# A change to a kernel

A Trainium2 kernel in Tile. Each change is traced through the code before it is run; then its result is given, and at the end why.

## The inputs

From the reference program:

~~~python
kernel_name = 'mk_macaron_d2_jaxref_r8_e0b0c8'
~~~

The reference program's inputs, by name, type and shape:

~~~text
L0_attn_x: float32 [4, 512, 128]
L0_attn_wq: float32 [128, 128]
L0_attn_wk: float32 [128, 128]
L0_attn_wv: float32 [128, 128]
L0_attn_out_w: float32 [128, 128]
L0_attn_out_b: float32 [128]
L0_ffn_q_node_w: float32 [15, 128]
L0_ffn_q_node_b: float32 [15]
L0_ffn_q_w1: float32 [16, 128, 64]
L0_ffn_q_b1: float32 [16, 64]
L0_ffn_q_w2: float32 [16, 64, 128]
L0_ffn_q_b2: float32 [16, 128]
L0_ffn_k_node_w: float32 [15, 128]
L0_ffn_k_node_b: float32 [15]
L0_ffn_k_w1: float32 [16, 128, 64]
L0_ffn_k_b1: float32 [16, 64]
L0_ffn_k_w2: float32 [16, 64, 128]
L0_ffn_k_b2: float32 [16, 128]
L0_ffn_v_node_w: float32 [15, 128]
L0_ffn_v_node_b: float32 [15]
L0_ffn_v_w1: float32 [16, 128, 64]
L0_ffn_v_b1: float32 [16, 64]
L0_ffn_v_w2: float32 [16, 64, 128]
L0_ffn_v_b2: float32 [16, 128]
L1_attn_norm_w: float32 [128]
L1_attn_W_in: float32 [128, 512]
L1_attn_conv_w: float32 [256, 4]
L1_attn_conv_b: float32 [256]
L1_attn_W_x: float32 [256, 96]
L1_attn_W_dt: float32 [64, 256]
L1_attn_b_dt: float32 [256]
L1_attn_A_log: float32 [256, 16]
L1_attn_D: float32 [256]
L1_attn_W_out: float32 [256, 128]
L1_ffn_gate_w: float32 [8, 128]
L1_ffn_gate_bias: float32 [8]
L1_ffn_w1: float32 [8, 256, 128]
L1_ffn_w2: float32 [8, 128, 256]
L1_ffn_w3: float32 [8, 256, 128]
L1_ffn_sw1: float32 [256, 128]
L1_ffn_sw2: float32 [128, 256]
L1_ffn_sw3: float32 [256, 128]
~~~

## The kernel

This version passes the check below. Parts that the changes do not touch are left out, as marked.

~~~python
from contextlib import ExitStack
from functools import partial
from itertools import cycle
import ml_dtypes
import numpy as np
import concourse.bacc as bacc
import concourse.bass as bass
import concourse.tile as tile
from concourse import mybir
from concourse._compat import with_exitstack
from concourse.bass import ts
from concourse.bass_utils import run_bass_kernel_spmd
F32 = mybir.dt.float32
# ... lines 14 to 20 left out
P = 128
B, S, D = 4, 512, 128
NT = S // P
# ... lines 24 to 31 left out
TIMES = dict(
# ... lines 33 to 50 left out
    consts=(361.2, 362.2),
    s0=(374.7, 417.7, 419.7, 505.7),
    s1=(474.9, 519.2, 521.2, 607.2),
    s2=(562.0, 605.0, 607.0, 692.9),
    s3=(653.8, 696.7, 698.7, 785.6),
    f0=(609.5, 623.7, 634.6, 687.6),
    f1=(685.4, 699.6, 705.3, 758.3),
    f2=(709.0, 723.2, 729.8, 797.5),
    f3=(766.3, 780.5, 787.5, 846.6),
)
HEAD_LAG = 0.39
HEADS, HD = 16, 8
# ... lines 63 to 76 stand in the diff
BUFS = {
# ... lines 78 to 91 stand in the diff
    const = ctx.enter_context(tc.tile_pool(name="const", bufs=1))
    wp = ctx.enter_context(tc.tile_pool(name="work", bufs=1))
    psum = ctx.enter_context(tc.tile_pool(name="psum", bufs=None, space=bass.MemoryType.PSUM))
    def bank(role):
        return psum.tile([P, S], F32, tag=role, name=role, bufs=BANKS[role])
    scratch = const.tile([P, SCRATCH], F32, tag="scratch", name="scratch")
    turns, taken_of = {}, [0]
    def tiny(shape, tag, bufs=2):
        n = int(np.prod(shape[1:]))
        if tag not in turns:
            first = taken_of[0]
            taken_of[0] += bufs * n
            assert taken_of[0] <= SCRATCH
            turns[tag] = cycle([scratch[:, first + n * i : first + n * i + n] for i in range(bufs)])
        out = next(turns[tag])
        if len(shape) == 2:
            return out
        names = "abcd"[: len(shape) - 1]
        sizes = dict(zip(names, shape[1:]))
        return out.rearrange(f"p ({' '.join(names)}) -> p {' '.join(names)}", **sizes)
    def work(role, shape=(S,), dtype=F32):
        return wp.tile([P, *shape], dtype, tag=role, name=role, bufs=BUFS[role])
    def load(name, engine, dtype=F32):
        src = t[name]
        dst = const.tile(list(src.shape), dtype, tag=f"c_{name}", name=f"c_{name}")
        engine.dma_start(out=dst, in_=src)
        return dst
    def move(out, in_):
        nc.sync.dma_start(out=out.bitcast(F32), in_=in_.bitcast(F32))
    def flat(a):
        return a if len(a.shape) == 2 else a.rearrange("p a b -> p (a b)")
    def split(hi, lo, src, by=None):
        nc.scalar.copy(hi, src)
        (by or nc.gpsimd).tensor_sub(lo, src, hi)
    def load_split(name, src, shape, alloc_hi, alloc_lo, engine, by=None):
        raw = work("stage", shape)
        engine.dma_start(out=raw, in_=src)
        split(alloc_hi, alloc_lo, raw, by)
        return raw
    def mm3(ps, lhs, rhs, start=True, stop=True):
        (lh, ll), (rh, rl) = lhs, rhs
        nc.tensor.matmul(ps, lhsT=lh, rhs=rl, start=start, stop=False)
        nc.tensor.matmul(ps, lhsT=ll, rhs=rh, start=False, stop=False)
        nc.tensor.matmul(ps, lhsT=lh, rhs=rh, start=False, stop=stop)
    kept = const.tile([P, KEPT], F32, tag="kept", name="kept")
    cut = 0
    def keep(n):
        nonlocal cut
        cut += n
        assert cut <= KEPT
        return kept[:, cut - n : cut]
    rows = keep(B * S).rearrange("p (b n d) -> p b n d", b=B, n=NT)
    x = [rows[:, b] for b in range(B)]
    nc.sync.dma_start(out=x[0], in_=t["x"][0].rearrange("(n p) d -> p n d", p=P))
    small = keep(t["small"].shape[1])
    nc.sync.dma_start(out=small, in_=t["small"])
    rounded = const.tile([P, (2 + TREES) * D + 2 * EXPERTS], F32R, tag="rounded", name="rounded")
    nodes = rounded[:, :D], rounded[:, D : 2 * D]
    fb2 = rounded[:, 2 * D : (2 + TREES) * D].rearrange("p (k d) -> p k d", k=TREES)
    gate_w = rounded[:, -2 * EXPERTS : -EXPERTS], rounded[:, -EXPERTS:]
    load_split("nodes", t["nodes"], [P], *nodes, nc.scalar)
    whole = keep((3 * P + S) // 2).bitcast(BF16)
    nc.scalar.dma_start(out=whole, in_=t["whole"])
    leafpath, ident_h, future_t = (whole[:, ts(k, P)] for k in range(3))
    future = whole[:, 3 * P :]
    at = {}
    col = 0
    for name, n in SMALL:
        at[name] = small[:, col : col + n]
        col += n
    ident = at["ident"]
    def split_tree(k):
        by = nc.vector if k == 0 else None
        hi, lo = work("ring", [NCH * P], F32R), work("ring", [NCH * P], F32R)
        load_split("fff_w1", t[f"fff_w1_{k}"], [NCH * P], hi, lo, nc.sync, by)
        for part, src in enumerate((hi, lo)):
            move(t["tree_parts"][:, k, part, :], src)
        return (hi, lo), second_weights(k)
    def second_weights(k):
# ... lines 171 to 173 left out
    def second_bias(k, raw):
# ... lines 175 to 177 left out
        ps = bank("tree_tr")[:, :D]
        for c in range(NCH):
            nc.tensor.matmul(
                ps, lhsT=b1[:, c, :], rhs=raw[:, c, :], start=(c == 0), stop=(c == NCH - 1)
            )
        nc.vector.tensor_add(b2, b2, ps)
        nc.scalar.copy(fb2[:, k, :], b2)
# ... lines 185 to 190 left out
    def late_loads():
        nonlocal rope, aw, out_w, out_b
        table = const.tile([P, 2 * S + 2 * D], F32, tag="table", name="table")
        rope = table[:, : 2 * S].rearrange("p (k s) -> p k s", k=2)
# ... lines 195 to 197 left out
        for k, (hi, lo) in enumerate(aw):
            load_split("attn_w", t[f"attn_w{k}"], [D], hi, lo, nc.sync)
        out_w, out_b = table[:, 2 * S : 2 * S + D], table[:, 2 * S + D :]
        nc.sync.dma_start(out=table[:, 2 * S :], in_=t["out_wb"])
        yield
    neg_b1 = keep(TREES * NCH)
    nc.vector.tensor_scalar_mul(neg_b1, at["fff_b1"], -1.0)
    def inverse_root(out, v):
        shape = list(out.shape)
        y, s = (tiny(shape, f"{r}_{shape[1]}", 4) for r in ("root", "step"))
        nc.vector.tensor_scalar(
            y.bitcast(I32), v.bitcast(I32), -0.5, float(0x5F3759DF), ALU.mult, ALU.add
        )
        for k in range(3):
            nc.vector.tensor_mul(s, y, y)
            nc.vector.scalar_tensor_tensor(s, s, -0.5, v, ALU.mult, ALU.mult)
            nc.vector.scalar_tensor_tensor(out if k == 2 else y, s, 1.5, y, ALU.add, ALU.mult)
    def stats(b, square=False):
        st = tiny([P, NT, 6], "bn", 4)
        mv = tiny([P, NT, 2], "mv", 4)
# ... lines 218 to 222 left out
        var, rstd, shift = (tiny([P, n, NT], f"{r}_{n}", 4) for r in ("var", "rstd", "shift"))
        nc.vector.tensor_scalar_add(var[:, 0, :], mv[:, :, 1], EPS)
        if square:
            nc.vector.scalar_tensor_tensor(
                var[:, 1, :], var[:, 0, :], EPS, mv[:, :, 1], ALU.mult, ALU.add
            )
        inverse_root(rstd, var)
        mean = mv[:, :, 0].unsqueeze(1).to_broadcast([P, n, NT])
        nc.vector.scalar_tensor_tensor(shift, mean, -1.0, rstd, ALU.mult, ALU.mult)
        return [(rstd[:, k, :], shift[:, k, :]) for k in range(n)]
    def layer_norm(b, rstd, shift, on_act=False, role="ln"):
        ln = work(role)
        for i in range(NT):
            out, by, to = ln[:, ts(i, P)], rstd[:, i : i + 1], shift[:, i : i + 1]
            if on_act:
                nc.scalar.activation(out, x[b][:, i, :], AF.Identity, scale=by, bias=to)
            else:
                nc.gpsimd.tensor_scalar(out, x[b][:, i, :], by, to, ALU.mult, ALU.add)
        return ln
    def transposed(src, role):
        ps = bank(role)
        for i in range(NT):
            nc.tensor.transpose(ps[:, ts(i, P)], src[:, ts(i, P)], ident)
        return ps
    def features(src, role, scale=None):
        ps = transposed(src, role)
        hi, lo = work("xh", dtype=F32R), work("xl", dtype=F32R)
        if scale is None:
            nc.scalar.copy(hi, ps)
            nc.vector.tensor_sub(lo, ps, hi)
        else:
            nc.scalar.mul(hi, ps, scale)
            nc.vector.scalar_tensor_tensor(lo, ps, scale, hi, ALU.mult, ALU.subtract)
        return hi, lo
    def fetch_tree(k):
        w = []
        for m in range(2):
            w.append(work("ring", [NCH * P], F32R))
            move(w[m], t["tree_parts"][:, k, m, :])
        return tuple(w), second_weights(k)
    def tree_prep(b, st):
        ln = layer_norm(b, *stats(b)[0], st.call == 0)
        yield
        st.xn = xn = features(ln, "tree_tr")
        yield
        ps = bank("tree_tr")
        mm3(ps, nodes, xn)
        bits = work("bits", dtype=BF16)
        nc.vector.tensor_scalar(bits, ps, at["node_b"], 0.0, ALU.add, ALU.is_ge)
        yield
        ps = bank("tree_tr")
        nc.tensor.matmul(ps, lhsT=leafpath, rhs=bits, start=True, stop=True)
        taken = work("taken", dtype=U8)[:ALL_LEAVES]
        nc.vector.tensor_scalar(taken, ps[:ALL_LEAVES], 0.0, None, ALU.is_equal)
        rows = t["fff_taken"][st.call]
        nc.sync.dma_start(out=rows, in_=taken)
        st.masks = []
        for k in range(TREES):
            mask = work("mask", (NCH, S), U8)
            pairs = rows[k * LEAVES : (k + 1) * LEAVES].rearrange("(c l) s -> l c s", l=2)
            for m in range(2):
                nc.sync.dma_start(
                    out=mask[m * LEAF_W : (m + 1) * LEAF_W],
                    in_=pairs[m : m + 1].to_broadcast([LEAF_W, NCH, S]),
                )
            st.masks.append(mask)
        st.sel = work("sel", dtype=F32R)
        nc.vector.tensor_scalar(st.sel, ps, 0.0, None, ALU.is_equal)
    def tree_main(b, st):
        xn = st.xn
        weights = [fetch_tree(0) if st.call else tree_parts[0]]
        pairs = work("tree_q", (2, S), F32R), work("tree_k", (2, S), F32R)
        st.qk = [(m[:, 0, :], m[:, 1, :]) for m in pairs]
# ... lines 296 to 298 left out
        def first(n):
            k, c = divmod(n, NCH)
            if c == 0:
                if k + 1 < TREES:
                    if st.call:
                        weights.append(fetch_tree(k + 1))
                    else:
                        weights.append(split_tree(k + 1))
            if c == 4 and k and not st.call:
                second_bias(k, weights[k][1])
            ps = bank("start" if st.call == 0 and n < NCH and n % 2 else "tree_mm")
            mm3(ps, [m[:, ts(c, P)] for m in weights[k][0]], xn)
            full = work("full")
            nc.vector.scalar_tensor_tensor(
                full, ps, neg_b1[:, n : n + 1], st.masks[k][:, c, :], ALU.max, ALU.mult
            )
            return full
        def second(n, h):
            k, c = divmod(n, NCH)
            if c == 0:
                accs[k] = bank("tree_acc")
            acc = accs[k]
            nc.tensor.matmul(acc, lhsT=weights[k][1][:, c, :], rhs=h, start=(c == 0), stop=False)
            if c < NCH - 1:
                return
            nc.tensor.matmul(acc, lhsT=fb2[:, k, :], rhs=st.sel, start=False, stop=True)
            if k < 2:
                q = st.qk[k]
                scale = D**-0.5 if k == 0 else 1.0
                nc.scalar.mul(q[0], acc, scale)
                nc.vector.scalar_tensor_tensor(q[1], acc, scale, q[0], ALU.mult, ALU.subtract)
            else:
                st.vf = work("vf")
                nc.scalar.copy(st.vf, acc)
        later = Later(LAG)
        for n in range(TREES * NCH):
            h = first(n)
            later.step()
            later.add(partial(second, n, h))
            yield
        while later.queue:
            later.step()
            if later.queue:
                yield
    def tree_attention(b, st):
        v = work("v")
        (nc.scalar.copy if BY["v"] == "act" else nc.vector.tensor_copy)(v, transposed(st.vf, "tree_tr"))
        yield
        den, nmx = tiny([P, NT], "den"), tiny([P, NT], "nmx")
        probs = {}
        def score(i):
            ps = bank("attend")
            mm3(ps, [m[:, ts(i, P)] for m in st.qk[0]], st.qk[1])
            nc.vector.tensor_reduce(nmx[:, i : i + 1], ps, AX.X, ALU.max, negate=True)
            probs[i] = work("p")
            nc.scalar.activation(
                probs[i], ps, AF.Exp, bias=nmx[:, i : i + 1], accum_out=den[:, i : i + 1]
            )
        def turn(i):
            ps = transposed(probs[i], "attend")
            probs[i] = work("pT")
            (nc.vector.tensor_copy if i % 2 and BY["turn"] == "dve" else nc.scalar.copy)(probs[i], ps)
        def mix(i):
            out = bank("attend")[:, :D]
            for j in range(NT):
                nc.tensor.matmul(
                    out,
                    lhsT=probs[i][:, ts(j, P)],
                    rhs=v[:, ts(j, P)],
# ... lines 368 to 370 left out
            half = tiny([P, 1], "half")
            nc.vector.reciprocal(half, den[:, i : i + 1])
            nc.vector.tensor_scalar_mul(half, half, 0.5)
            nc.vector.scalar_tensor_tensor(
                x[b][:, i, :], out, half, x[b][:, i, :], ALU.mult, ALU.add
            )
        for step in range(NT + 2):
            for lag, f in enumerate((score, turn, mix)):
                if 0 <= step - lag < NT:
                    f(step - lag)
                    if step < NT + 1:
# ... lines 382 to 396 stand in the diff
        for m in range(2):
# ... lines 398 to 405 stand in the diff
        xn = features(ln, "head_tr")
        yield
        parts = work("head_q", (2, S), F32R), work("head_k", (2, S), F32R)
        for k in range(2):
            r = [work("rot"), work("rot")]
            for m in range(2):
                ps = bank("head_tr")
                mm3(ps, aw[2 * k + m], xn)
                nc.vector.tensor_mul(r[m], ps, rope[:, m, :])
                yield
            nc.gpsimd.tensor_add(r[0], r[0], r[1])
            scale = HD**-0.5 if k == 0 else 1.0
            hi, lo = parts[k][:, 0, :], parts[k][:, 1, :]
            nc.scalar.mul(hi, r[0], scale)
            nc.vector.scalar_tensor_tensor(lo, r[0], scale, hi, ALU.mult, ALU.subtract)
        ps = bank("head_tr")
        for i in range(NT):
            mm3(ps[:, ts(i, P)], [m[:, ts(i, P)] for m in xn], aw[4])
        nc.scalar.copy(
            by_head[:, b % 2, :, :, :HD], ps.rearrange("p (n h d) -> p n h d", n=NT, h=HEADS)
# ... lines 426 to 499 stand in the diff
        mixed = []
        def take():
            mixed.append(work("mixed"))
            nc.scalar.copy(mixed[0], acc)
        def turn():
# ... lines 505 to 547 stand in the diff
        yield
        oT = work("oT")
        nc.scalar.copy(oT, transposed(st.o, "head_tr"))
        yield
        ps = bank("head_tr")
        for i in range(NT):
            nc.tensor.matmul(ps[:, ts(i, P)], lhsT=oT[:, ts(i, P)], rhs=out_w, start=True, stop=True)
        nc.vector.tensor_add(flat(x[b]), flat(x[b]), ps)
    def split_experts():
        nonlocal lower
        load_split("gate_w", t["gate_w"], [EXPERTS], *gate_w, nc.sync)
        lower = keep(EXPERTS * EXPERTS).rearrange("p (a b) -> p a b", a=EXPERTS)
        nc.sync.dma_start(out=lower, in_=t["lower"])
        for e in range(EXPERTS + 1):
            w = work("moe_w", (2, 2 * INTER), F32R)
            load_split("moe", t["moe_w13"][:, e, :], [2 * INTER], w[:, 0, :], w[:, 1, :], nc.sync)
            move(t["moe_parts"][:, e], w)
            yield
    def fetch_expert(e):
# ... lines 567 to 572 left out
        move(w, t["moe_parts"][:, e])
        return w, w2
    def expert_prep(b, st):
        ln = layer_norm(b, *stats(b)[0], True)
        yield
        st.xn = xn = features(ln, "moe_tr")
        yield
        E = EXPERTS
        ps = bank("moe_tr")
        mm3(ps[:E], gate_w, xn)
        lgT = work("lgT")
        nc.scalar.copy(lgT[:E], ps[:E])
        yield
        ps = bank("moe_tr")
        for i in range(NT):
            nc.tensor.transpose(ps[:, ts(i, E)], lgT[:E, ts(i, P)], ident[:E, :E])
        lg = ps[:, : NT * E].rearrange("p (n e) -> p n e", e=E)
        def g(name, shape):
            return tiny([P, *shape], f"g_{name}", 1)
        top, tot = g("top", [NT]), g("tot", [NT])
        ex, sc, bi, rank = (g(n, [NT, E]) for n in ("ex", "sc", "bi", "rank"))
        st.comb = tiny([P, NT, E], "comb")
        gt, eq = g("gt", [NT, E, E]), g("eq", [NT, E, E])
        def over(a):
            return a.unsqueeze(2).to_broadcast([P, NT, E])
        nc.vector.tensor_reduce(top, lg, AX.X, ALU.max)
        nc.vector.tensor_sub(ex, lg, over(top))
        nc.scalar.activation(ex, ex, AF.Exp)
        nc.vector.tensor_reduce(tot, ex, AX.X, ALU.add)
        nc.vector.reciprocal(tot, tot)
        nc.vector.tensor_mul(sc, ex, over(tot))
        nc.vector.tensor_add(bi, sc, at["gate_b"].unsqueeze(1).to_broadcast([P, NT, E]))
        other = bi.unsqueeze(2).to_broadcast([P, NT, E, E])
        own = bi.unsqueeze(3).to_broadcast([P, NT, E, E])
        nc.vector.tensor_tensor(gt, other, own, ALU.is_gt)
        nc.vector.tensor_tensor(eq, other, own, ALU.is_equal)
        nc.vector.tensor_mul(eq, eq, lower.unsqueeze(1).to_broadcast([P, NT, E, E]))
        nc.vector.tensor_add(gt, gt, eq)
        nc.vector.tensor_reduce(rank, gt, AX.X, ALU.add)
        nc.vector.tensor_scalar(rank, rank, 1.5, 0.25, ALU.is_lt, ALU.mult)
        nc.vector.tensor_mul(st.comb, rank, sc)
        yield
    def expert_main(b, st, last):
        xn = st.xn
        weights = [fetch_expert(e) for e in range(AHEAD)]
        def first(e, c):
            w13 = [weights[e][0][:, k, :] for k in range(2)]
            ps1, ps3 = bank("moe_1"), bank("moe_3")
            mm3(ps1, [m[:, ts(c, P)] for m in w13], xn)
            mm3(ps3, [m[:, ts(2 + c, P)] for m in w13], xn)
            u = work(f"u{c}")
            nc.scalar.activation(u, ps1, AF.Tanh, scale=0.5)
            nc.vector.scalar_tensor_tensor(u, u, 1.0, ps1, ALU.add, ALU.mult)
            if (2 * e + c) % POOL_E[0] < POOL_E[1]:
                v = work("v3")
                nc.scalar.copy(v, ps3)
# ... lines 629 to 632 left out
        def second(e, h):
            w2 = weights[e - e % 4][1]
            acc = bank("moe_acc")
            for i in range(NT):
                for c in range(2):
                    nc.tensor.matmul(
                        acc[:, ts(i, P)],
                        lhsT=h[c][:, ts(i, P)],
# ... lines 641 to 644 left out
            if e < EXPERTS:
                y = work("y")
                for i in range(NT):
                    nc.scalar.mul(y[:, ts(i, P)], acc[:, ts(i, P)], st.comb[:, i, e : e + 1])
                nc.gpsimd.tensor_add(flat(x[b]), flat(x[b]), y)
            else:
                nc.vector.scalar_tensor_tensor(
                    flat(x[b]), acc, 0.25, flat(x[b]), ALU.mult, ALU.add
                )
        later = Later(LAG_EXPERT)
        for e in range(EXPERTS + 1):
            if e + AHEAD < EXPERTS + 1:
                weights.append(fetch_expert(e + AHEAD))
            h = []
            for c in range(2):
                h.append(first(e, c))
                later.step()
                yield
            later.add(partial(second, e, h))
        while later.queue:
            later.step()
            if later.queue:
                yield
        if last:
            store(b)
    def state_consts():
# ... lines 671 to 673 left out
        w_dt = flat(all_w[:, 4:6, :])
# ... lines 675 to 678 left out
        A = keep(2 * NST)
        nc.scalar.activation(A, at["A_log"], AF.Exp)
        nc.vector.tensor_scalar_mul(A, A, -1.0)
        taps = keep(10)
        nc.vector.tensor_scalar_mul(taps, at["conv"], 0.5)
        nc.vector.tensor_scalar_mul(w_out, w_out, 0.5)
        return A, taps
    def state_prep(b, st, consts):
        _, taps = consts()
# ... lines 688 to 690 left out
        nc.gpsimd.tensor_add(flat(x[b]), flat(x[b]), ln)
        yield
        xn = features(hid, "state", at["norm_w"])
        yield
        xs, sz = work("xs", (2, S)), work("sz", (2, S))
        st.xs, st.sz = xs, sz
        for c in range(2):
            ps = bank("state")
            mm3(ps, [m[:, ts(c, P)] for m in w_in], xn)
            tap = taps[:, c * 4 : c * 4 + 4]
            cv = work("conv")
            if BY["conv"] == "act":
                nc.scalar.activation(cv, ps, AF.Identity, scale=tap[:, 3:4], bias=taps[:, 8 + c : 9 + c])
            else:
                nc.vector.tensor_scalar(cv, ps, tap[:, 3:4], taps[:, 8 + c : 9 + c], ALU.mult, ALU.add)
            for k in range(1, 4):
                nc.vector.scalar_tensor_tensor(
                    cv[:, k:], ps[:, : S - k], tap[:, 3 - k : 4 - k], cv[:, k:], ALU.mult, ALU.add
                )
            nc.scalar.activation(xs[:, c, :], cv, AF.Tanh)
            nc.vector.scalar_tensor_tensor(xs[:, c, :], xs[:, c, :], 1.0, cv, ALU.add, ALU.mult)
            yield
        for c in range(2):
            ps = bank("state")
            mm3(ps, [m[:, ts(2 + c, P)] for m in w_in], xn)
            nc.scalar.activation(sz[:, c, :], ps, AF.Tanh, scale=0.5)
            nc.vector.scalar_tensor_tensor(sz[:, c, :], sz[:, c, :], 1.0, ps, ALU.add, ALU.mult)
            yield
        ps = bank("state")
# ... lines 720 to 722 left out
        nc.scalar.copy(xd, ps)
        yield
        st.bcs = bcs = work("bcs", (GROUPS, 2, S))
        rows = t["bc_rows"][b]
        nc.sync.dma_start(out=rows.rearrange("n k s -> (n k) s"), in_=xd[RANK : RANK + 2 * NST])
        for q in range(GROUPS):
            src = rows[q * OF_GROUP : (q + 1) * OF_GROUP]
            nc.sync.dma_start(
                out=bcs[:, q], in_=src.unsqueeze(0).to_broadcast([CH, OF_GROUP, 2, S])
            )
        yield
        u, e = work("dt", (2, S)), work("dtx", (2, S))
        pos = work("pos", (2, S))
        for c in range(2):
            ps = bank("state")
            nc.tensor.matmul(ps, lhsT=w_dt[:, ts(c, P)], rhs=xd, start=True, stop=True)
            b_dt = at["b_dt"][:, c : c + 1]
            nc.scalar.activation(e[:, c, :], ps, AF.Abs, bias=b_dt)
            if BY["pos"] == "act":
                nc.scalar.activation(pos[:, c, :], ps, AF.Relu, bias=b_dt)
            else:
                nc.vector.tensor_scalar(pos[:, c, :], ps, b_dt, 0.0, ALU.add, ALU.max)
            yield
        nc.scalar.activation(e, e, AF.Exp, scale=-1.0)
        if BY["one"] == "act":
            nc.scalar.add(u, e, 1.0)
# ... lines 749 to 752 left out
        nc.gpsimd.tensor_sub(pos, pos, e)
        by = nc.gpsimd if BY["plus"] == "pool" else nc.vector
        for c in range(2):
            by.tensor_add(u[:, c, :], u[:, c, :], pos[:, c, :])
        dt, dtx = u, e
        nc.gpsimd.tensor_mul(dtx, dt, xs)
        yield
        for c in range(2):
            for m, src in enumerate((dt, dtx)):
                nc.sync.dma_start(out=t["state_rows"][b, c, m], in_=src[:, c, :])
        yield
    def spread(out, rows):
        nc.sync.dma_start(out=out, in_=rows.unsqueeze(1).to_broadcast([CH, OF_GROUP, S]))
    def state_main(b, st, consts):
        A = consts()[0]
        xs, sz, bcs = st.xs, st.sz, st.bcs
        accs = {}
        def sums(c, q, hs):
            if q == 0:
                accs[c] = bank("state_acc")
# ... lines 773 to 780 left out
        def close(c):
            nc.vector.scalar_tensor_tensor(
                xs[:, c, :], xs[:, c, :], at["D"][:, c : c + 1], accs[c], ALU.mult, ALU.add
            )
            nc.gpsimd.tensor_mul(xs[:, c, :], xs[:, c, :], sz[:, c, :])
        later = Later(LAG_STATE)
        for c in range(2):
            dt, dtx = work("dts", (4, S)), work("dtxs", (4, S))
            rows = t["state_rows"][b, c].rearrange("m (g r) s -> m g r s", r=CH)
            for g in range(4):
                for m, to in enumerate((dt, dtx)):
                    spread(to[:, g, :], rows[m, g])
            for q in range(GROUPS):
                hs = []
                for g in range(4):
                    k = (4 * c + g) * GROUPS + q
                    dA, h = bank("decay"), work("states")
                    hs.append(h)
                    nc.scalar.activation(dA, dt[:, g, :], AF.Exp, scale=A[:, k : k + 1])
                    nc.vector.tensor_mul(h, dtx[:, g, :], bcs[:, q, 0, :])
                    nc.vector.tensor_tensor_scan(h, dA, h, 0.0, ALU.mult, ALU.add)
                    nc.gpsimd.tensor_mul(h, h, bcs[:, q, 1, :])
                    later.step()
                    yield
                later.add(partial(sums, c, q, hs))
                if q == GROUPS - 1:
                    later.add(partial(close, c))
        while later.queue:
            later.step()
            yield
        ps = bank("state_tr")
        for i in range(NT):
            for c in range(2):
                nc.tensor.matmul(
                    ps[:, ts(i, P)],
                    lhsT=xs[:, c, ts(i, P)],
# ... lines 817 to 820 left out
        nc.vector.tensor_add(flat(x[b]), flat(x[b]), ps)
# ... lines 822 to 825 left out
    def job(start, end, steps, gen, *after):
        jobs.append(Job(start, end, steps, gen, after))
        return jobs[-1]
    def once(f):
        made = []
        def get():
            if not made:
                made.append(f())
            return made[0]
        return get
    def early(f):
        f()
        yield
    heads, states = once(head_consts), once(state_consts)
    done = [None] * B
    def needs(*a):
        return [j for j in a if j is not None]
    def add_tree(name):
        b, (p0, p1, m0, m1, a0, a1) = int(name[1]), TIMES[name]
        st = State()
        st.call = next(calls)
# ... lines 847 to 872 stand in the diff
        b, (p0, p1, m0, m1) = int(name[1]), TIMES[name]
        st = State()
        p = job(p0, p1, 4, expert_prep(b, st), *needs(done[b]))
        steps = 2 * (EXPERTS + 1) + LAG_EXPERT
        done[b] = job(m0, m1, steps, expert_main(b, st, name[0] == "f"), p)
    def add_state(name):
        b, (p0, p1, m0, m1) = int(name[1]), TIMES[name]
        st = State()
        p = job(p0, p1, 13, state_prep(b, st, states), *needs(done[b]))
        done[b] = job(m0, m1, 33 + LAG_STATE, state_main(b, st, states), p)
    job(*TIMES["loads"], 1, late_loads())
    if stages > 2:
        job(*TIMES["split"], EXPERTS + 1, split_experts())
    if stages > 4:
        job(*TIMES["consts"], 1, early(states))
    layers = dict(T=add_tree, h=add_head, t=add_tree, e=add_expert, s=add_state, f=add_expert)
    for layer, add in list(layers.items())[:stages]:
        for name in sorted((n for n in TIMES if n[0] == layer and n[1:].isdigit()), key=lambda n: TIMES[n][0]):
            add(name)
# ... lines 892 to 900 left out
class Later:
    def __init__(self, lag):
        self.lag, self.queue = lag, []
    def add(self, call, more=0):
        self.queue.append([self.lag + more, call])
# ... lines 906 to 915 left out
        self.start, self.end, self.steps, self.gen, self.after = start, end, steps, gen, after
# ... lines 917 to 920 left out
        for a in self.after:
            while not a.done:
                a.step()
        try:
            next(self.gen)
        except StopIteration:
            self.done = True
        self.k += 1
SMALL = [
    ("ident", P),
    ("node_b", 1),
# ... lines 932 to 938 stand in the diff
    ("D", 2),
]
def _head_rows():
    rows = []
    for u in range(2):
        for j in range(4):
            for d in range(HD):
                for g in range(2):
                    rows.append((u * HALF + 2 * j + g) * HD + d)
    return np.array(rows)
def _rounded(v):
    m, e = np.frexp(np.asarray(v, np.float64))
    return np.ldexp(np.rint(m * 4096) / 4096, e)
def _constants():
    f = np.float32
    leafpath = np.zeros((P, P), f)
    leafpath[CONST_ROW, ALL_LEAVES:LEAF_LO] = 1.0
    leafpath[CONST_ROW, LEAF_LO + ALL_LEAVES :] = 1.0
    for k in range(TREES):
        for leaf in range(LEAVES):
            node = 0
            for d in range(DEPTH):
                right = leaf >> (DEPTH - 1 - d) & 1
                for base in (0, LEAF_LO):
                    leafpath[k * NODES + node, base + k * LEAVES + leaf] += -1.0 if right else 1.0
                    leafpath[CONST_ROW, base + k * LEAVES + leaf] += right
                node = 2 * node + 1 + right
    rows = _head_rows()
    half = D // 2
    freqs = f(1.0) / f(10000.0) ** (np.arange(half, dtype=f) / f(half))
    ang = freqs[:, None] * np.arange(S, dtype=f)[None, :]
# ... lines 970 to 992 stand in the diff
    for p in range(P):
        gather[p, p // OF_GROUP] = 1.0
    return {
        "whole": np.concatenate(
            [leafpath, np.eye(P, dtype=f), k_after_q.T, np.zeros((P, S - P), f), k_after_q], axis=1
        ).astype(ml_dtypes.bfloat16),
        "rope": rope.astype(f),
        "q_bias": q_bias.astype(f),
# ... lines 1001 to 1007 stand in the diff
        out = np.zeros((rows, cols), f)
        out[: m.shape[0], : m.shape[1]] = m
# ... lines 1010 to 1016 stand in the diff
    fb2 = np.zeros((P, TREES, D), f)
    for k in range(TREES):
        arrays[f"fff_w1_{k}"] = fff["w1"][k].transpose(1, 0, 2).reshape(D, LEAVES * LEAF_W)
        arrays[f"fff_w2_{k}"] = by_chunk(fff["w2"][k].reshape(LEAVES * LEAF_W, D))
        for base in (0, LEAF_LO):
            fb2[base + k * LEAVES : base + (k + 1) * LEAVES, k] = fff["b2"][k]
    arrays["fff_b2"] = fb2
    b1 = np.zeros((NCH, TREES, 2, LEAF_W, P), f)
    for k in range(TREES):
        for leaf in range(LEAVES):
            for base in (0, LEAF_LO):
                b1[leaf // 2, k, leaf % 2, :, base + k * LEAVES + leaf] = fff["b1"][k][leaf]
    arrays["fff_b1"] = b1.transpose(2, 3, 1, 0, 4).reshape(P, TREES * NCH, P)
    rows = _head_rows()
    for k, n in enumerate(("wq", "wk")):
        w = a[f"L0_attn_{n}"]
        arrays[f"attn_w{2 * k}"] = w[rows].T
        arrays[f"attn_w{2 * k + 1}"] = w[(rows + D // 2) % D].T
    arrays["attn_w4"] = a["L0_attn_wv"].T
    out_b = np.broadcast_to(a["L0_attn_out_b"], (P, D))
    arrays["out_wb"] = np.concatenate([a["L0_attn_out_w"].T, out_b], axis=1)
    arrays["gate_w"] = a["L1_ffn_gate_w"].T
    w13 = [np.concatenate([a[f"L1_ffn_w{n}"], a[f"L1_ffn_sw{n}"][None]]) for n in "13"]
    arrays["moe_w13"] = np.concatenate(w13, axis=1).transpose(2, 0, 1)
    w2 = np.concatenate([a["L1_ffn_w2"], a["L1_ffn_sw2"][None]])
    arrays["moe_w2"] = by_chunk(w2.transpose(0, 2, 1).reshape(-1, D))
    arrays["w_in"] = a["L1_attn_W_in"]
    w = arrays["state_w"]
    w_x = a["L1_attn_W_x"]
    pairs = w_x[:, RANK:].reshape(DIN, 2, NST).swapaxes(1, 2).reshape(DIN, 2 * NST)
    w[:, 0:2] = by_chunk(padded(np.concatenate([w_x[:, :RANK], pairs], axis=1), DIN, P))
    w[:, 2:4] = by_chunk(a["L1_attn_W_out"])
    w[:, 4:6] = padded(a["L1_attn_W_dt"], P, DIN).reshape(P, 2, P)
    parts = {
        "ident": np.eye(P, dtype=f),
        "fff_b1": np.concatenate([v.reshape(-1, P) for v in fff["b1"]]).T,
# ... lines 1053 to 1059 stand in the diff
        "b_dt": by_chunk(a["L1_attn_b_dt"]),
        "A_log": a["L1_attn_A_log"].reshape(-1, CH, GROUPS, OF_GROUP).transpose(1, 3, 0, 2).reshape(P, -1),
        "D": by_chunk(a["L1_attn_D"]),
    }
    assert all(parts[n].shape == (P, k) for n, k in SMALL)
    arrays["small"] = np.concatenate([parts[n] for n, _ in SMALL], axis=1)
    return {n: np.ascontiguousarray(v) for n, v in arrays.items()}
def build(arrays, stages=6):
    nc = bacc.Bacc("TRN2", target_bir_lowering=False, num_devices=1)
    t = {
        n: nc.dram_tensor(f"in_{n}", v.shape, mybir.dt.from_np(v.dtype), kind="ExternalInput").ap()
        for n, v in arrays.items()
# ... lines 1072 to 1074 left out
    t["fff_taken"] = nc.dram_tensor("fff_taken", (2 * B, ALL_LEAVES, S), U8).ap()
    t["bc_rows"] = nc.dram_tensor("bc_rows", (B, NST, 2, S), F32).ap()
    t["maxima"] = nc.dram_tensor("maxima", (B, 2, 2, 2, 4 * NT, P), F32R).ap()
    t["state_rows"] = nc.dram_tensor("state_rows", (B, 2, 2, P, S), F32).ap()
    t["out"] = nc.dram_tensor("out", (B, S, D), F32, kind="ExternalOutput").ap()
# ... lines 1080 to 1082 left out
def kernel(**inputs):
    arrays = _arrays({n: np.asarray(v) for n, v in inputs.items()})
    nc = build(arrays)
    r = run_bass_kernel_spmd(nc, [{f"in_{n}": v for n, v in arrays.items()}], core_ids=[0])
    return r.results[0]["out"]
~~~

## The check

Each version is built for the chip and then run in the instruction-level simulator with its race detector on. The run must end, and the outputs must be finite and agree with the reference within bounds. A version can fail by a data race, a semaphore race, a deadlock, NaN or inf, wrong values, a read of memory that it has not written, or a refusal by the build. The simulator fills memory that was never written with NaN and refuses most reads of bytes that still belong to an earlier tile. Tile gives a tile its slot at its first write; tiles of one tag take their slots in the order in which the code first writes them, while other ready work may be reordered; a deadlock over slots is found when the kernel is built.

## Change 1, to the kernel above

~~~diff
--- before.py
+++ after.py
@@ -63,14 +63,14 @@
 HALF = HEADS // 2
 V_COLS = (HEADS - 1) * (HD + 1) + 32
 FAR = 2.0**100
-R_BIAS, R_HH, R_LH, R_HL, R_MAX = 0, 24, 56, 88, 120
+R_HH, R_LH, R_HL, R_MAX, R_HEAD = 6, 14, 22, 30, 32
 EXPERTS, INTER = 8, 256
 NST, RANK = 16, 64
 DIN = 256
 SCRATCH = 1280
 KEPT = 2880
 AHEAD = 5
-LAG, LAG_MIX, LAG_EXPERT, LAG_STATE = 5, 4, 3, 5
+LAG, LAG_MIX, LAG_EXPERT, LAG_STATE = 5, 2, 3, 5
 OF_GROUP = 4
 GROUPS = NST // OF_GROUP
 CH = P // OF_GROUP
@@ -78,14 +78,14 @@
     **dict(ring=8, stage=5, b1=1, b2=1, ln=3, xh=1, xl=4),
     **dict(bits=1, taken=2, mask=2, sel=3, full=8, tree_q=1, tree_k=2),
     **dict(vf=1, v=1, p=3, pT=3),
-    **dict(q_bias=4, k_bias=2, bias=3, vv=2, rot=1, head_q=3, head_k=2, km=6, maxima=2),
+    **dict(q_bias=4, k_bias=4, bias=2, vv=2, rot=1, head_q=3, head_k=2, maxima=2),
     **dict(pt=6, mixed=2, o=3, oT=2),
     **dict(moe_w=1, lgT=1, u0=4, u1=3, y=2, v3=3),
     **dict(hid=1, xs=3, sz=2, conv=1, xd=1, bcs=1, dt=3, dtx=2, pos=2, dts=2, dtxs=2, states=8),
 }
 BY = dict(conv="act", pos="act", one="act", plus="dve", v="act", turn="dve", end="dve")
 POOL_E = (9, 1)
-BANKS = dict(start=3, tree_tr=3, tree_mm=3, tree_acc=1, attend=2, head_tr=1, head_max=1, head_turn=1, head_acc=1, head_sc=2, moe_tr=1, moe_1=3, moe_3=2, moe_acc=2, state=2, decay=2, state_acc=1, state_tr=1)
+BANKS = dict(start=3, tree_tr=3, tree_mm=3, tree_acc=1, attend=2, head_tr=1, head_max=2, head_turn=1, head_acc=1, head_sc=2, moe_tr=1, moe_1=3, moe_3=2, moe_acc=2, state=2, decay=2, state_acc=1, state_tr=1)
 @with_exitstack
 def macaron(ctx: ExitStack, tc: tile.TileContext, t: dict, stages: int = 6):
     nc = tc.nc
@@ -382,15 +382,17 @@
                         yield
     def head_consts():
         qs, ks = [], []
-        for n, lst, name in ((4, qs, "q_bias"), (2, ks, "k_bias")):
-            for u in range(n):
-                stack = work(name, (2, S), F32R)
-                nc.gpsimd.memset(stack.bitcast(F32), 1.0)
-                for g in range(2):
-                    raw = work("bias")
-                    nc.sync.dma_start(out=raw[:R_HH], in_=t[name][u % 2, g])
-                    nc.scalar.copy(stack[:R_HH, g, :], raw[:R_HH])
-                lst.append(stack)
+        for u in range(2):
+            for lst, name in ((ks, "k_bias"), (qs, "q_bias")):
+                raw = work("bias", (2, S))
+                nc.gpsimd.memset(raw, 1.0)
+                for j in range(4):
+                    nc.sync.dma_start(
+                        out=raw[R_HEAD * j : R_HEAD * j + R_HH], in_=t[name][u, j]
+                    )
+                for row in range(2):
+                    lst.append(work(name, (2, S), F32R))
+                    nc.scalar.copy(lst[-1], raw)
         vv = work("vv", (2, NT, V_COLS))
         nc.gpsimd.memset(vv, 0.0)
         by_head = vv[:, :, :, : HEADS * (HD + 1)].rearrange("p m n (h c) -> p m n h c", h=HEADS)
@@ -398,8 +400,8 @@
             nc.gpsimd.memset(by_head[:, m, :, :, HD:], 1.0)
         return qs, ks, (vv, by_head)
     def head_prep(b, st, consts):
-        all_qs, _, (_, by_head) = consts()
-        st.qs = all_qs[b % 2 * 2 : b % 2 * 2 + 2]
+        all_qs, all_ks, (_, by_head) = consts()
+        st.qs, st.ks = (a[b % 2 :: 2] for a in (all_qs, all_ks))
         ln = layer_norm(b, *stats(b)[0])
         nc.gpsimd.tensor_add(x[b], x[b], out_b.unsqueeze(1).to_broadcast([P, NT, D]))
         yield
@@ -426,74 +428,94 @@
         )
         st.parts = [m[:, k, :] for m in parts for k in range(2)]
         yield
-    def head_stack(b, st, consts, u):
-        ks = consts()[1]
+    def head_stack(b, st, u):
         qh, ql, kh, kl = st.parts
-        half = slice(u * 64, u * 64 + 64)
-        for row, q, k in ((R_HH, qh, kh), (R_LH, ql, kh), (R_HL, qh, kl)):
-            move(ks[u][row : row + 32], k[half])
-            move(st.qs[u][row : row + 32], q[half])
-        yield
-    def head_keys(b, st, consts, u, g):
-        ks = consts()[1]
-        km = st.km[u, g] = [work("km", (2, S), F32R) for _ in range(2)]
         for j in range(4):
-            nc.gpsimd.tensor_scalar(
-                km[j // 2][:, j % 2, :], ks[u][:, g, :], at["head"][:, j : j + 1], 0.0, ALU.mult, ALU.add
+            own = slice(u * 64 + j * 16, u * 64 + j * 16 + 16)
+            for row, q, k in ((R_HH, qh, kh), (R_LH, ql, kh), (R_HL, qh, kl)):
+                to = slice(R_HEAD * j + row, R_HEAD * j + row + HD)
+                move(st.ks[u][to], k[own])
+                move(st.qs[u][to], q[own])
+        yield
+    def of_head(stack, w, n, rows=R_HEAD):
+        j, g = 2 * w + n // 2, n % 2
+        return stack[R_HEAD * j : R_HEAD * j + rows, g, :]
+    ONE_EACH = ((0,), (2,)), ((1,), (3,))
+    TWO_EACH = (((0, 1), (2, 3)),)
+    def in_turn(banks):
+        return [(m, js[k]) for k in range(len(banks[0])) for m, js in enumerate(banks)]
+    def products(role, banks, width, lhs, rhs, causal=False):
+        views = [
+            bank(role)[:, : len(js) * width].rearrange("p (h k) -> p h k", h=len(js))
+            for js in banks
+        ]
+        for m, n in in_turn(banks):
+            k = banks[m].index(n)
+            nc.tensor.matmul(
+                views[m][:, k, :],
+                lhsT=lhs(n),
+                rhs=rhs(n),
+                start=(k == 0),
+                stop=(not causal and k == len(banks[m]) - 1),
             )
-        yield
-    def head_scores(b, st, u, g):
-        qs, km = st.qs[u], st.km[u, g]
-        nmx = st.nmx[u, g] = tiny([P, 4, NT], "hmax", 3)
+        if causal:
+            for view in views:
+                lost = future_t.unsqueeze(1).to_broadcast([P, view.shape[1], P])
+                nc.tensor.matmul(view[:, :, :P], lhsT=ident_h, rhs=lost, start=False, stop=True)
+        return views
+    def head_scores(b, st, u, w):
+        qs, ks = st.qs[u], st.ks[u]
+        nmx = st.nmx[u, w] = tiny([P, 4, NT], "hmax", 3)
         for i in range(NT):
             kw = (i + 1) * P
-            each = 2 if i < 2 else 1
-            for j0 in range(0, 4, each):
-                if i + j0:
+            for m, banks in enumerate(TWO_EACH if i < 2 else ONE_EACH):
+                if i + m:
                     yield
-                view = bank("head_max")[:, : each * kw].rearrange("p (h k) -> p h k", h=each)
-                nc.tensor.matmul(
-                    view,
-                    lhsT=qs[:R_MAX, g, ts(i, P)],
-                    rhs=km[j0 // 2][:R_MAX, j0 % 2 : j0 % 2 + each, :kw],
-                    start=True,
-                    stop=True,
+                views = products(
+                    "head_max",
+                    banks,
+                    kw,
+                    lambda n: of_head(qs, w, n, R_MAX)[:, ts(i, P)],
+                    lambda n: of_head(ks, w, n, R_MAX)[:, :kw],
                 )
-                for n in range(each):
-                    nc.vector.tensor_tensor_reduce(
-                        view[:, n, :],
-                        view[:, n, :],
-                        future[:, S - kw :],
-                        -1.0,
-                        float(np.finfo(np.float32).max),
-                        ALU.add,
-                        ALU.min,
-                        nmx[:, j0 + n, i : i + 1],
-                    )
-    def head_maxima(b, st, u, g):
+                for view, js in zip(views, banks):
+                    for k, n in enumerate(js):
+                        nc.vector.tensor_tensor_reduce(
+                            view[:, k, :],
+                            view[:, k, :],
+                            future[:, S - kw :],
+                            -1.0,
+                            float(np.finfo(np.float32).max),
+                            ALU.add,
+                            ALU.min,
+                            nmx[:, n, i : i + 1],
+                        )
+    def head_maxima(b, st, u, w):
         ps = bank("head_turn")[: 4 * NT, :P]
-        nc.tensor.transpose(ps, flat(st.nmx[u, g]), ident)
+        nc.tensor.transpose(ps, flat(st.nmx[u, w]), ident)
         parts = work("maxima", (2, P), F32R)[: 4 * NT]
         nc.scalar.copy(parts[:, 0, :], ps)
         nc.vector.tensor_sub(parts[:, 1, :], ps, parts[:, 0, :])
-        rows = t["maxima"][b, u, g]
+        rows = t["maxima"][b, u, w]
         move(rows.rearrange("k r s -> r k s"), parts)
-        move(st.qs[u][R_MAX:, g, :], rows.rearrange("k (j n) s -> (k j) (n s)", n=NT))
+        for n in range(4):
+            to = of_head(st.qs[u], w, n)[R_MAX:]
+            move(to, rows[:, ts(n, NT), :].rearrange("k n s -> k (n s)"))
         yield
     mix_later = Later(LAG_MIX)
-    def head_mix(b, st, consts, u, g):
+    def head_mix(b, st, consts, u, w):
         vv = consts()[2][0]
-        km, qs = st.km[u, g], st.qs[u]
-        if (u, g) == (0, 0):
+        ks, qs = st.ks[u], st.qs[u]
+        if (u, w) == (0, 0):
             st.o = work("o")
         acc = bank("head_acc")
         def mix(kt, prob):
-            for j in range(4):
-                h = u * HALF + 2 * j + g
+            for n in range(4):
+                h = u * HALF + 4 * w + n
                 nc.tensor.matmul(
-                    acc[32 * j : 32 * j + 32, kt * P :],
+                    acc[32 * n : 32 * n + 32, kt * P :],
                     lhsT=vv[:, b % 2, kt, h * (HD + 1) : h * (HD + 1) + 32],
-                    rhs=prob[j],
+                    rhs=prob[n],
                     start=(kt == 0),
                     stop=(kt == NT - 1),
                 )
@@ -505,43 +527,35 @@
             ps = transposed(mixed[0], "head_turn").rearrange("p (n j c) -> p n j c", n=NT, j=4)
             rden = tiny([P, NT, 4], "rden")
             nc.vector.reciprocal(rden, ps[:, :, :, HD])
-            view = st.o.rearrange("p (n u j g d) -> p n u j g d", n=NT, u=2, j=4, g=2)
+            view = st.o.rearrange("p (n u w j d) -> p n u w j d", n=NT, u=2, w=2, j=4)
             nc.vector.tensor_mul(
-                view[:, :, u, :, g, :],
+                view[:, :, u, w, :, :],
                 ps[:, :, :, :HD],
                 rden.unsqueeze(3).to_broadcast([P, NT, 4, HD]),
             )
         for kt in range(NT):
-            n = S - kt * P
-            prob = []
-            each = (1, 1, 2, 4)[kt]
-            for j0 in range(0, 4, each):
-                view = bank("head_sc")[:, : each * n].rearrange("p (h k) -> p h k", h=each)
-                for j in range(each):
-                    nc.tensor.matmul(
-                        view[:, j, :],
-                        lhsT=km[(j0 + j) // 2][:, (j0 + j) % 2, ts(kt, P)],
-                        rhs=qs[:, g, kt * P :],
-                        start=(j == 0),
-                        stop=False,
-                    )
-                nc.tensor.matmul(
-                    view[:, :, :P],
-                    lhsT=ident_h,
-                    rhs=future_t.unsqueeze(1).to_broadcast([P, each, P]),
-                    start=False,
-                    stop=True,
+            width = S - kt * P
+            prob = {}
+            for banks in ONE_EACH if kt < 2 else TWO_EACH:
+                views = products(
+                    "head_sc",
+                    banks,
+                    width,
+                    lambda n: of_head(ks, w, n)[:, ts(kt, P)],
+                    lambda n: of_head(qs, w, n)[:, kt * P :],
+                    True,
                 )
-                pt = work("pt")[:, : each * n].rearrange("p (h k) -> p h k", h=each)
-                nc.scalar.activation(pt, view, AF.Exp)
-                prob += [pt[:, j, :] for j in range(each)]
+                for view, js in zip(views, banks):
+                    pt = work("pt")[:, : len(js) * width].rearrange("p (h k) -> p h k", h=len(js))
+                    nc.scalar.activation(pt, view, AF.Exp)
+                    prob.update({n: pt[:, k, :] for k, n in enumerate(js)})
                 mix_later.step()
-                if j0 + each == 4:
+                if len(prob) == 4:
                     mix_later.add(partial(mix, kt, prob))
                     if kt == NT - 1:
                         mix_later.add(take)
                         mix_later.add(turn, 1)
-                if (kt, j0) != (NT - 1, 0):
+                if kt < NT - 1:
                     yield
     def head_end(b, st):
         mix_later.flush()
@@ -847,26 +861,23 @@
         p = job(p0, p1, 4, tree_prep(b, st), *needs(done[b]))
         m = job(m0, m1, TREES * NCH + LAG, tree_main(b, st), p)
         done[b] = job(a0, a1, 3 * NT, tree_attention(b, st), m)
-    keys, mixes = [], []
+    mixes = []
     def add_head(name):
         b, (p0, p1, start, end) = int(name[1]), TIMES[name]
         st = State()
-        st.km, st.nmx = {}, {}
+        st.nmx = {}
         quad = (end - start) / 4
         p = job(p0, p1, 6, head_prep(b, st, heads), *needs(done[b]))
         for q in range(4):
             u, g = q // 2, q % 2
             s0 = start + quad * q
             if g == 0:
-                p = job(
-                    s0 - 11, s0 - 10, 1, head_stack(b, st, heads, u), p, *keys[-3:-2], *mixes[-6:-5]
-                )
-            keys.append(job(s0 - 6, s0 - 5, 1, head_keys(b, st, heads, u, g), p))
-            a = job(s0, s0 + quad, 11, head_scores(b, st, u, g), keys[-1])
+                p = job(s0 - 11, s0 - 10, 1, head_stack(b, st, u), p, *mixes[-7:-6])
+            a = job(s0, s0 + quad, 6, head_scores(b, st, u, g), p)
             s0 += quad
             m = job(s0 + 0.1 * quad, s0 + quad, 1, head_maxima(b, st, u, g), a)
             s0 += quad * HEAD_LAG
-            mixes.append(job(s0, s0 + quad, 11, head_mix(b, st, heads, u, g), m, *mixes[-1:]))
+            mixes.append(job(s0, s0 + quad, 6, head_mix(b, st, heads, u, g), m, *mixes[-1:]))
         s0 += quad * 1.25
         done[b] = job(s0, s0 + 0.25 * quad, 3, head_end(b, st), mixes[-1])
     def add_expert(name):
@@ -932,7 +943,6 @@
     ("fff_b1", TREES * NCH),
     ("gate_b", EXPERTS),
     ("norm_w", 1),
-    ("head", 4),
     ("conv", 10),
     ("b_dt", 2),
     ("A_log", 2 * NST),
@@ -970,23 +980,19 @@
     sin, cos = np.sin(ang), np.cos(ang)
     rope = np.stack([np.concatenate([cos, cos]), np.concatenate([-sin, sin])], axis=1)[rows]
     pos = np.arange(S, dtype=np.float64)
-    q_bias = np.zeros((2, 2, R_HH, S), np.float64)
-    k_bias = np.zeros((2, 2, R_HH, S), np.float64)
-    for c in range(6):
-        k_bias[:, :, 4 * c : 4 * c + 4] = pos if c in (0, 3) else 1.0
+    q_bias = np.zeros((2, 4, R_HH, 2, S), np.float64)
+    k_bias = np.zeros((2, 4, R_HH, 2, S), np.float64)
+    for c in range(R_HH):
+        k_bias[:, :, c] = pos if c in (0, 3) else 1.0
     for h in range(HEADS):
         u, j, g = h // HALF, h % HALF // 2, h % 2
         slope = np.float64(f(2.0 ** (-8.0 * (h + 1) / HEADS)))
         up = _rounded(slope)
         for c, part in ((0, up), (3, slope - up)):
-            q_bias[u, g, 4 * c + j] = part
             lost = -part * pos
-            q_bias[u, g, 4 * (c + 1) + j] = _rounded(lost)
-            q_bias[u, g, 4 * (c + 2) + j] = lost - _rounded(lost)
-    row = np.arange(P)
-    of_row = np.where(row < R_HH, row % 4, (row - R_HH) % 32 // HD)
-    of_row[R_MAX:] = row[R_MAX:] % 4
-    head = (of_row[:, None] == np.arange(4)).astype(f)
+            q_bias[u, j, c, g] = _rounded(part)
+            q_bias[u, j, c + 1, g] = _rounded(lost)
+            q_bias[u, j, c + 2, g] = _rounded(lost - _rounded(lost))
     k_after_q = np.triu(np.full((P, P), -FAR, f), 1)
     lower = np.tril(np.ones((EXPERTS, EXPERTS), f), -1)
     gather = np.zeros((P, P), f)
@@ -1001,7 +1007,7 @@
         "k_bias": k_bias.astype(f),
         "lower": np.broadcast_to(lower, (P, EXPERTS, EXPERTS)),
         "state_w": np.concatenate([np.zeros((P, 6, P), f), gather.reshape(P, 1, P)], axis=1),
-    }, head
+    }
 def _arrays(a):
     f = np.float32
     def padded(m, rows, cols):
@@ -1010,7 +1016,7 @@
         return out
     def by_chunk(v):
         return v.reshape(-1, P, *v.shape[1:]).swapaxes(0, 1)
-    arrays, head = _constants()
+    arrays = _constants()
     arrays["x"] = a["L0_attn_x"]
     fff = {n: [a[f"L0_ffn_{k}_{n}"] for k in "qkv"] for n in ("node_w", "node_b", "w1", "b1", "w2", "b2")}
     arrays["nodes"] = padded(np.concatenate(fff["node_w"]).T, P, P)
@@ -1053,7 +1059,6 @@
         "node_b": padded(np.concatenate(fff["node_b"])[:, None], P, 1),
         "gate_b": np.broadcast_to(a["L1_ffn_gate_bias"], (P, EXPERTS)),
         "norm_w": a["L1_attn_norm_w"][:, None],
-        "head": head,
         "conv": np.concatenate(
             [by_chunk(a["L1_attn_conv_w"]).reshape(P, -1), by_chunk(a["L1_attn_conv_b"])], axis=1
         ),
~~~

### Trace

1. Hunks in order.
 - Constants: `R_HH, R_LH, R_HL, R_MAX, R_HEAD = 6, 14, 22, 30, 32`; `LAG_MIX` 4 to 2.
 - BUFS: `k_bias` 2 to 4, `bias` 3 to 2 (now `(2, S)`), `km` removed. BANKS: `head_max` 1 to 2.
 - `head_consts`: raw stack memset to 1.0, six bias rows per head strip, two copies per u.
 - `head_prep`: `st.qs, st.ks = (a[b % 2 :: 2] ...)`.
 - `head_stack`: eight-row moves into 32-row strips. `head_keys` removed.
 - New `of_head`, `products`; `head_scores`, `head_maxima` and `head_mix` rewritten for four heads (u, w).
 - Jobs: waits re-counted to `*mixes[-7:-6]`.
 - Host arrays: bias shapes, `head` dropped from `SMALL`, `_constants` returns one dict.

2. Strip layout. Rows 0-5 bias, 6-13 HH, 14-21 LH, 22-29 HL, 30-31 maxima: 6+24=30, 30+2=32. Strip j holds heads u*8+2j and u*8+2j+1 at g=0,1 in the free dimension. `of_head` with w, n gives j=2w+n//2, g=n%2, so the head is u*8+4w+2(n//2)+n%2 = u*8+4w+n. That equals `h = u * HALF + 4 * w + n`. The output view `(n u w j d)` has head u*8+w*4+j. Consistent.

3. Rows in projections. `_head_rows` orders u, j, d, g: row u*64+j*16+2d+g. `own` is 16 partitions u*64+j*16 onward, in (d, g) order. `move(st.ks[u][to], k[own])` has a destination of [8, 2, S] and a source of [16, S]. Are unequal shapes accepted? The earlier code moved `k[half]` of [64, S] into `ks[u][row:row+32]` of [32, 2, S], the same reshape: partition-major element order (p, g, s) against (2p+g, s). Element counts: 8*2*512 = 16*512. The order agrees with (d, g). The destination's dim 0 steps partitions and the source's dim 0 steps partitions, so the DMA rule on partitions holds.

4. Who writes each row of a stack before it is read? `raw` is memset whole to 1.0, then for j=0..3 rows 32j..32j+5 arrive by DMA; then `nc.scalar.copy(lst[-1], raw)` writes all 128 partitions and both g. Rows 30-31 in ks stay 1.0 (never moved to), in qs take the maxima. Rows 6-29 take moves in both. No row is unwritten. `t[name][u, j]` is `[R_HH, 2, S]` against `raw[32j:32j+6]` of [6, 2, S]. Host arrays are `(2, 4, R_HH, 2, S)`: match.
 Memset and copy start at partition 0; only DMAs start at 6, 14, 22 or 30. `of_head` operands start at 0/32/64/96, legal row positions.

5. Slots of the constants. Loop u=0: ks first, two `k_bias` tiles for u=0, then two `q_bias`; u=1 the same. Lists: ks=[u0r0,u0r1,u1r0,u1r1]. `a[b % 2 :: 2]` gives for b=0 [u0r0,u1r0], for b=1 [u0r1,u1r1]; index u works. Four tiles per tag, bufs=4. `bias` is allocated four times over 2 slots, each used and released by its copies. Each qs/ks set is reused by b and b+2.

6. Bias arithmetic. k row c: pos at 0 and 3, otherwise 1. q rows: up, −up·pos rounded, its remainder, then the low part likewise. Sum: up·kpos − up·qpos + lo·kpos − lo·qpos = slope·(kpos−qpos). `lost - _rounded(lost)` is now rounded too; `_rounded` keeps 12 bits, which fits the F32R copy. pos up to 511 is exact. The g axis is set at `[u, j, c, g]`, so all heads are covered.

7. Scores. R_MAX=30 rows, contraction 30: bias plus qh·kh + ql·kh + qh·kl. Moves: R_HH q=qh,k=kh; R_LH ql,kh; R_HL qh,kl. Correct. Reading `[:30]` avoids stale maxima. Then mix contracts 32 rows: k rows 30,31 are 1.0 and q rows are hi and lo of the negative maximum. The reduction uses `-1.0` scale, ADD, MIN, as before, so nmx holds −max. Sign fits.

8. PSUM in `products`. ONE_EACH = ((0,),(2,)), ((1,),(3,)): banks pair heads 0 and 2, in row strips 2w and 2w+1, each in its own bank. TWO_EACH = (((0,1),(2,3)),): bank 0 has heads 0,1 (both j=2w, same row strip), bank 1 has heads 2,3 (strip 2w+1). `in_turn` gives (0,0),(1,2),(0,1),(1,3). So different row tiles go to different banks at once; within one bank only one row strip writes. The Trainium skill's PSUM page says different row tiles may not access one bank together. Score matmuls satisfy this.
 The causal matmul uses `ident_h` with 128 rows, into a bank that a 32-row tile has just written. Is that a different row tile at the same time? The full-array tile occupies the strip's rows too, so it shares the sub-arrays and follows it. The skill's measured collision is between row tiles of one tiling mode; it does not state a rule for a 32-row against a 128-row tile, and it does say matmuls complete in program order. Open but weak; the old code wrote both with full-height tiles, so this pairing is new.
 The view `view[:, :, :P]` covers each head's first P columns; width S−kt·P starts at query tile kt, the diagonal. Output width: kt=0 512, kt=1 384, each one head; kt=2 256·2=512; kt=3 128·2=256. All fit.
 Start flags: `start=(k==0)` clears the bank's bits, the second head finds its columns clear and overwrites. For a non-causal pair stop comes at k=1; scores: i=0 width 128·2, i=1 256·2, i=2 384, i=3 512. All fit 512.

9. Slots of banks. `head_max` takes two banks at once: `views` is built first, and BANKS head_max=2. First writes are in turn 0, 1. With bufs=2 the next pair waits for the reductions of the earlier pair, which depend only on completed matmuls. No cycle. `head_sc` 2 already. Total banks: the BANKS figures exceed 8 if every tag lives at once (3+3+3+1+2+...), so the psum pool with `bufs=None` evidently shares over time by some unseen mechanism; head 1+2+1+1+2=7 plus head_tr=1 was 7, now 8 among head_tr, head_max, head_turn, head_acc, head_sc: 1+2+1+1+2 = 7. Corrected: the head roles sum to 7, formerly 6. But state roles 2+2+1+1, moe 1+3+2+2 and tree 3+3+3+1+2 also exist. With tags held for the whole kernel 36 banks would be needed before the change too, so slots must be reclaimed between tags; whether heads with concurrent trees then deadlock rests on unseen pool behaviour.

10. Deadlock over `pt` and `mix_later`. pt=6. kt=0: two groups, each two tiles, 4 pts, added after the second with lag 2. `mix_later.step()` runs per group, inside the outer loop. kt=1: group 0 makes tiles 5,6 before step 1 of lag; group 1 makes tiles 7,8. Lines of `Later.step` are left out; a lag of 2 in `first`/`later.step`/`add` style means the call runs at the second or third step. Added after kt=0's step 2. Step at kt=1 group 0 (lag 2→1), step at kt=1 group 1 comes after writing tiles 7,8. Tiles 7 and 8 need two of the slots of tiles 1-4, which mix(0) frees. mix(0) needs `vv`, tiles 1-4 and `acc`, never tile 7, so it is ready work for PE and no cycle forms. At the next head_mix, its mix(0) is added after its step 2, behind the earlier mix(3), `take` and `turn`, so the single `head_acc` slot sees its old reader first.

11. Wait counts. `head_stack` of the i-th head overwrites the set used by head i−2. At u=0, `mixes` has 4i entries; the last reader of that u is 4(i−2)+1 = 4i−7, that is `mixes[-7]`. At u=1 it has 4i+2 entries; the reader is 4(i−2)+3 = 4i−5, again `[-7]`. With 4 or 6 entries the slice is empty; with 8 it gives entry 1. Do delayed calls read the stacks after the job is done? `mix` reads `vv` and `prob`; `ks` and `qs` are read at once in `products`, whose lambdas run before `kt` changes. The count holds, given heads sorted into alternating parity (the `h` entries of TIMES are left out).

12. `head_maxima`. nmx flat row is n*NT+i, so `rows[:, ts(n, NT), :]` is [2, 4, 128], flattened to [2, 512]; `to` is rows 30-31 of the strip, [2, 512]. The two pair members w=0 and w=1 touch strips 0-1 and 2-3. Scores read only `[:30]`, so their values do not depend on the maxima rows. Reuse of the DRAM rows is per (b, u, w).

13. Space and leftovers. `km` frees 6·4 KiB; `k_bias` adds 8 KiB, `bias` goes from 6 to 8 KiB: net −14 KiB. No printed use of `at["head"]`, `keys` or `st.km` remains; `small` shrinks by four columns and the assertion on SMALL is met from both sides. `prob` as a dict is indexed 0-3 in `mix`, and holds all four when added.

14. Weighing. Layout, bias sum, slots, wait counts and shapes all close. The riskiest new access is the pair of row-tiled F32R matmuls issued back to back; `ONE_EACH`/`TWO_EACH` give each row strip its own bank, which closes the collision. Left open are the 128-row causal matmul behind a 32-row one in the same bank, which shares its rows, and the pool's handling of a seventh head bank. Forecast: the version should pass.

Verdict before the run: it passes the check (chance of passing: 77 in 100).

### Result

The version passed the check.

## Why change 1 passed

A near version produced NaN or inf:

~~~text
NonfiniteError: dt.float32@head_sc_1121_set:[[512, 128], [1, 512]]_acted has 6 nonfinite elements, 0.0091552734375%
~~~

From that version to this one:

~~~diff
--- before.py
+++ after.py
@@ -151,7 +151,8 @@
     gate_w = rounded[:, -2 * EXPERTS : -EXPERTS], rounded[:, -EXPERTS:]
     load_split("nodes", t["nodes"], [P], *nodes, nc.scalar)
-    whole = keep((P + S) // 2).bitcast(BF16)
+    whole = keep((3 * P + S) // 2).bitcast(BF16)
     nc.scalar.dma_start(out=whole, in_=t["whole"])
-    leafpath, future = whole[:, :P], whole[:, P:]
+    leafpath, ident_h, future_t = (whole[:, ts(k, P)] for k in range(3))
+    future = whole[:, 3 * P :]
     at = {}
     col = 0
@@ -444,5 +445,5 @@
     def in_turn(banks):
         return [(m, js[k]) for k in range(len(banks[0])) for m, js in enumerate(banks)]
-    def products(role, banks, width, lhs, rhs):
+    def products(role, banks, width, lhs, rhs, causal=False):
         views = [
             bank(role)[:, : len(js) * width].rearrange("p (h k) -> p h k", h=len(js))
@@ -456,6 +457,10 @@
                 rhs=rhs(n),
                 start=(k == 0),
-                stop=(k == len(banks[m]) - 1),
+                stop=(not causal and k == len(banks[m]) - 1),
             )
+        if causal:
+            for view in views:
+                lost = future_t.unsqueeze(1).to_broadcast([P, view.shape[1], P])
+                nc.tensor.matmul(view[:, :, :P], lhsT=ident_h, rhs=lost, start=False, stop=True)
         return views
     def head_scores(b, st, u, w):
@@ -539,12 +544,9 @@
                     lambda n: of_head(ks, w, n)[:, ts(kt, P)],
                     lambda n: of_head(qs, w, n)[:, kt * P :],
+                    True,
                 )
                 for view, js in zip(views, banks):
                     pt = work("pt")[:, : len(js) * width].rearrange("p (h k) -> p h k", h=len(js))
                     nc.scalar.activation(pt, view, AF.Exp)
-                    own = pt[:, :, :P]
-                    nc.gpsimd.affine_select(
-                        own, own, [[0, len(js)], [1, P]], ALU.is_ge, 0.0, 0, -1
-                    )
                     prob.update({n: pt[:, k, :] for k, n in enumerate(js)})
                 mix_later.step()
@@ -999,5 +1001,5 @@
     return {
         "whole": np.concatenate(
-            [leafpath, np.zeros((P, S - P), f), k_after_q], axis=1
+            [leafpath, np.eye(P, dtype=f), k_after_q.T, np.zeros((P, S - P), f), k_after_q], axis=1
         ).astype(ml_dtypes.bfloat16),
         "rope": rope.astype(f),
~~~

The easiest place to break is the exponential in `head_mix`. `head_scores` takes its maximum after adding `future`, so it covers only the query's own key and earlier ones. The diagonal tile in `head_mix` also holds later keys, where the bias slope·(kpos−qpos) is positive: for head 0, up to 2^-0.5·127, about 89.8, before the content score. fp32 exp overflows near 88.7.

The near version ran `nc.scalar.activation(pt, view, AF.Exp)` on those unmasked scores and zeroed the later keys afterwards with `affine_select`. Its message names the activation of `head_sc_1121`: 6 of 128·512 = 65536 elements, 0.00916%. Head 0 is the likely head; the message does not name one. The check fails a version for NaN or inf, and the message shows that this covers a value on the way, even if a later select would discard it.

This version keeps the mask ahead of the exponential. `products(..., True)` adds `lhsT=ident_h, rhs=lost` into `view[:, :, :P]` with `start=False, stop=True`; `k_after_q.T` holds −2^100 exactly where the key follows the query, exact in bfloat16, so exp gives 0. The score matmuls keep `stop` false when `causal`, and every head's first 128 columns are the diagonal tile. The old kernel had the same matmul inline; the change moved it into `products`.

The trace in hindsight. The forecast was right, but the trace did not ask whether exp could overflow where the key follows the query. Step 8 came nearest, checking that `view[:, :, :P]` is the diagonal.

One step is false. Step 9: "36 banks would be needed before the change too". BANKS sums to 33 now (tree roles 12, head 7, moe 8, state 6) and 32 before.

Step 9 rested on pool behaviour that the printed code does not show, step 10 on left-out `Later.step` lines, step 11 on the unseen `h` entries of TIMES. The pass settles that the build found slots for the seven head banks and `pt`, and that the simulator accepts the 128-row mask matmul behind a 32-row one in a bank. It does not settle that pairing on a chip: not run.

To carry over. When a change moves a causal mask or rewrites the scores before an exponential, check that masked entries are lowered before it, because a maximum taken over unmasked keys does not bound the masked ones.
